# A change to a kernel

A Trainium2 kernel in raw Bass. Each change is traced through the code before it is run; then its result is given, and at the end why.

## The inputs

From the reference program:

~~~python
kernel_name = 'mk_decoder_postln_d1_seqx_r8_9e42a9'
~~~

The reference program's inputs, by name, type and shape:

~~~text
x: float32 [8, 128, 512]
ctx_4096: float32 [8, 128, 512]
L0_attn_scales_q: float32 [4, 4096]
L0_attn_scales_k: float32 [4, 1024]
L0_attn_scales_v: float32 [4, 1024]
L0_attn_scales_o: float32 [32, 512]
L0_attn_qw_q: int32 [512, 4096]
L0_attn_qw_k: int32 [512, 1024]
L0_attn_qw_v: int32 [512, 1024]
L0_attn_qw_o: int32 [4096, 512]
L0_xattn_Wq: float32 [512, 512]
L0_xattn_bq: float32 [512]
L0_xattn_Wk: float32 [512, 512]
L0_xattn_bk: float32 [512]
L0_xattn_Wv: float32 [512, 512]
L0_xattn_bv: float32 [512]
L0_ffn_weight: float32 [512, 512]
L0_ffn_lora_A: float32 [8, 512, 16]
L0_ffn_lora_B: float32 [8, 16, 512]
L0_ffn_gw1: float32 [32, 512]
L0_ffn_gb1: float32 [32]
L0_ffn_ln_gamma: float32 [32]
L0_ffn_ln_beta: float32 [32]
L0_ffn_gw2: float32 [8, 32]
L0_ffn_gb2: float32 [8]
~~~

## The kernel

This version passes the check below. Parts that the changes do not touch are left out, as marked.

~~~python
from contextlib import ExitStack
import numpy as np
import concourse.bass as bass
from concourse import mybir
F32 = mybir.dt.float32
F32R = mybir.dt.float32r
BF16 = mybir.dt.bfloat16
I32 = mybir.dt.int32
U32 = mybir.dt.uint32
ALU = mybir.AluOpType
ACT = mybir.ActivationFunctionType
AX = mybir.AxisListType
P = 128
NB = 8
T = NB * P
D = 512
KC = D // P
NKV = 8
QPK = 4
NT = 2 + QPK
HALF = T // 2
# ... lines 22 to 24 left out
NEG = -3.0e38
# ... lines 26 to 32 left out
CAPACITY = float(int(3.0 * T / E))
# ... lines 34 to 40 left out
ROPE_TILES = [0, 2, 3, 4, 5]
ARENA = 32768
HEADS_AT = 20480
OUTS = QPK * KC
RING = 3
LAST = 2 * NKV - 1
# ... lines 47 to 53 stand in the diff
        return
    eng.wait_ge(sem, value)
def build(nc, t, out):
    with ExitStack() as ctx:
        def sb(name, shape, dt=F32):
            return ctx.enter_context(nc.sbuf_tensor(name, shape, dt))
        def sem(name):
            return ctx.enter_context(nc.semaphore(name))
        with ExitStack() as first:
            x_hi = first.enter_context(nc.sbuf_tensor("x_hi", [P, KC, T], F32R))
            x_lo = first.enter_context(nc.sbuf_tensor("x_lo", [P, KC, T], F32R))
        late = sb("late", [P, 2 * KC * T])
        with ExitStack() as first:
            w_sb = first.enter_context(nc.sbuf_tensor("w_sb", [P, NT, KC, P], F32R))
        w_area = sb("w_area", [P, NT * KC * P])
        y = sb("y", [P, NB, D])
        consts = sb("consts", [P, 6, P])
        ident = consts[:, 0, :]
        ident_b = sb("ident_b", [P, P], BF16)
# ... lines 73 to 78 stand in the diff
            heads_lo = first.enter_context(nc.sbuf_tensor("heads_lo", [P, 2, QPK, HALF], F32R))
        arena = sb("arena", [P, ARENA])
        at = [0]
        def carve(*shape, base=None):
# ... lines 83 to 94 left out
        w_int = carve(NT * KC * P).bitcast(I32).rearrange("p (c g n) -> p c g n", c=NT, g=KC)
        wo_int = carve(QPK * D).bitcast(I32).rearrange("p (h n) -> p h n", h=QPK)
        q_t = carve(QPK, T)
        k_t = carve(T)
        v_sb = carve(NB, P)
        raw = carve(RING, HALF)
        turned = carve(2, HALF)
        raw_cos = carve(2, HALF)
        probs = carve(2, QPK, P)
        probs_t = carve(2, QPK, P)
        out_part = carve(2, HALF)
        scales = carve(NKV * NT * KC)
        out_scales = carve(NKV * OUTS)
        assert at[0] <= HEADS_AT, at[0]
        def scale_of(j, c, g):
            return scales[:, bass.ds((NT * KC) * j + (KC * c + g), 1)]
# ... lines 111 to 114 left out
        mask = consts[:, 1, :]
        def cos_of(c):
            return consts[:, 2 if c == 0 else 4, :]
        def sin_of(c):
            return consts[:, 3 if c == 0 else 5, :]
        def by_tile(v):
            return v.rearrange("p (b q) -> p b q", q=P)
        def every_tile(v):
            return v.unsqueeze(1).broadcast_to([P, BPH, P])
        x_stage = q_t
        raw_first = carve(NT, HALF, base=HEADS_AT)
        turned_first = carve(len(ROPE_TILES), HALF)
        cos_first = carve(len(ROPE_TILES), HALF)
# ... lines 128 to 133 left out
        x2_t = carve(KC, T)
        q2_t = carve(KC, T, base=16384)
        v2 = carve(NB, D, base=20480)
        wv2 = carve(KC, D, base=24576)
        ctx_t = carve(KC, T, base=28672)
        x_max = late[:, 0:XH * P]
        x_sum = w_area[:, 0:XH * P]
        k2_t = late[:, 3072:3072 + KC * T].rearrange("p (a b) -> p a b", b=T)
        att_t = late[:, XH * P:XH * P + 2 * D].rearrange("p (s n) -> p s n", s=2)
        bias_v = late[:, 3072 + KC * T:3072 + KC * T + D]
# ... lines 144 to 147 left out
        x3_t = carve(KC, T, base=16384)
# ... lines 149 to 157 left out
        tmp_t = carve_late(T)
        hid_t = carve_late(T)
# ... lines 160 to 175 left out
        assert late_at[0] <= 2 * KC * T
# ... lines 177 to 179 left out
        params = sb("params", [P, 3 * GH + E + E])
# ... lines 181 to 185 left out
        gw2_t = sb("gw2_t", [GH, E])
        bias_qk = sb("bias_qk", [P, 2 * KC])
        ones = sb("ones", [P, P])
        minus_half = sb("minus_half", [P, NB])
        stats = sb("stats", [P, NB, 6])
        mean_var = sb("mean_var", [P, NB, 2])
        var_eps = sb("var_eps", [P, NB])
        rstd = sb("rstd", [P, NB])
# ... lines 194 to 200 stand in the diff
        consts_in = sem("consts_in")
        x_in = [[sem(f"x_{half}_{g}_in") for g in range(KC)] for half in range(2)]
        w_first_in = [sem(f"w_first_{c}_in") for c in range(NT)]
        y_in = sem("y_in")
        scales_in = sem("scales_in")
# ... lines 206 to 211 stand in the diff
        w_ready = sem("w_ready")
        wo_ready = sem("wo_ready")
        group_done = sem("group_done")
        act_scaled = sem("act_scaled")
        dve_scaled = sem("dve_scaled")
        turned_in = [sem("turned_even_in"), sem("turned_odd_in")]
        first_turned_in = [sem(f"first_turned_{i}_in") for i in range(len(ROPE_TILES))]
        first_cos_done = [sem(f"first_cos_{i}_done") for i in range(len(ROPE_TILES))]
        first_sin_done = [sem(f"first_sin_{i}_done") for i in range(len(ROPE_TILES))]
        cos_done = sem("cos_done")
        sin_done = sem("sin_done")
        rotated = sem("rotated")
# ... lines 224 to 292 left out
        GROUPS = NT * KC
        RT = len(ROPE_TILES)
# ... lines 295 to 299 left out
        def wait_out_read(eng, p, u):
            if out_by_act(u):
                wait(eng, out_scaled, KC * p + u // KC + 1)
            else:
                wait(eng, out_added, DVE_TILES * QPK * p + dve_index(u) + 1)
        def scaled_count(p, c, g):
            if p == 0:
                return FIRST_SUMS.index(f"{c}.{g}") + 1
# ... lines 308 to 324 stand in the diff
            return product_bank(f"O{u}")
        def wait_turn_bank(f, name):
            at, body = TURNS.index(name) - 1, f
            while body >= -1:
# ... lines 329 to 333 left out
                if TURNS[at] != "V" and body >= 0:
                    wait(nc.tensor, probs_t_ready, BPH * body + int(TURNS[at][1:]) + 1)
                    return
# ... lines 337 to 345 stand in the diff
                if at < 0:
                    at, body = at + len(PRODUCTS), body - 1
                    continue
# ... lines 349 to 352 left out
                if kind == "G" and body == LAST and u // KC in K2_TILES and u % KC == 0:
                    wait(nc.tensor, proj2_copied, K2_TILES.index(u // KC) + 1)
                    return
                if kind == "O" and body >= 1:
                    wait_out_read(nc.tensor, body - 1, u)
# ... lines 358 to 366 stand in the diff
            if layer == 1:
                return banks[5]
            return banks[5 + b % 2] if b < BPH else banks[3]
        def proj2_bank(i):
            if i < BPH:
                return product_bank(f"G{KC * K2_TILES[i]}")
            return banks[i % 3]
        def rope_index(p, c):
            return RT * (p - 1) + ROPE_TILES.index(c)
        def wait_ring(eng, p, c):
            if p == 0:
                return
            if c == RING + 1:
                wait(eng, v_turned, p + 1)
            elif c >= RING:
                wait(eng, cos_done, rope_index(p, c - RING) + 1)
                wait(eng, sin_done, rope_index(p, c - RING) + 1)
            elif p > 1:
                wait(eng, cos_done, rope_index(p - 1, c + RING) + 1)
                wait(eng, sin_done, rope_index(p - 1, c + RING) + 1)
        @block.sync
        def _(sp):
            def load_x(half, g):
                sp.dma_start(x_stage[:, g, half * HALF:(half + 1) * HALF],
                             t["x_t"][:, g, half * HALF:(half + 1) * HALF]).then_inc(x_in[half][g], 16)
            def load_first_w(c):
                sp.dma_start(w_int[:, c], t["qkv"][0][:, c]).then_inc(w_first_in[c], 16)
            load_x(0, 0)
            load_first_w(0)
# ... lines 396 to 405 stand in the diff
                    wait(sp, wo_ready, QPK * j)
                if k < QPK:
                    sp.dma_start(wo_int[:, k, :], t["o"][j][:, k, :]).then_inc(wo_in, 16)
            def load_w_pieces(j, tiles):
                if 0 in tiles:
                    wait(sp, w_ready, NT * j)
                for c in tiles:
                    sp.dma_start(w_int[:, c], t["qkv"][j][:, c]).then_inc(w_in, 16)
            def turn(p, c):
                wait(sp, dve_scaled, summed_count(p, c))
                i = rope_index(p, c)
                if i > 1:
                    wait(sp, rotated, RT + i - 1)
                for a, b in ((0, 64), (64, 0)):
                    sp.dma_start(turned[a:a + 64, i % 2, :], raw[b:b + 64, c % RING, :]).then_inc(turned_in[i % 2], 16)
            def turn_first(c):
                wait(sp, dve_scaled, summed_count(0, c))
                i = ROPE_TILES.index(c)
# ... lines 424 to 432 stand in the diff
            load_w_pieces(1, range(NT))
            sp.dma_start(out_scales[:, :], t["o_scales"]).then_inc(out_scales_in, 16)
            sp.dma_start(bias_qk[:, :], t["bias_qk"]).then_inc(params_in, 16)
# ... lines 436 to 438 left out
            def first_phase(j):
                for k, c in enumerate(ROPE_TILES):
# ... lines 441 to 443 left out
            def second_phase(j):
                for k, c in enumerate(ROPE_TILES):
# ... lines 446 to 454 left out
            sp.wait_ge(w_ready, NT * NKV)
            sp.dma_start(wk2[:, :, :], t["wk2"]).then_inc(k2_in, 16)
            first_phase(NKV - 1)
            sp.wait_ge(wo_ready, QPK * NKV)
            sp.dma_start(wq2[:, :, :], t["wq2"]).then_inc(q2_in, 16)
            sp.wait_ge(group_done, GROUPS * 2 * NKV)
# ... lines 461 to 472 left out
        def _(pool):
            def convert(c):
                nc.gpsimd.tensor_scalar(w_sb[:, c], w_int[:, c], -ZERO, 1.0, ALU.add, ALU.mult).then_inc(w_ready, 1)
            def times_cos(p, c):
                i = rope_index(p, c)
                wait(pool, dve_scaled, summed_count(p, c))
                if i > 1:
                    wait(pool, rotated, RT + i - 1)
                nc.gpsimd.tensor_tensor(by_tile(raw_cos[:, i % 2, :]), by_tile(raw[:, c % RING, :]), every_tile(cos_of(c)),
                                        ALU.mult).then_inc(cos_done, 1)
            def times_sin(p, c):
                i = rope_index(p, c)
                wait(pool, turned_in[i % 2], 32 * (i // 2 + 1))
                nc.gpsimd.tensor_tensor(by_tile(turned[:, i % 2, :]), by_tile(turned[:, i % 2, :]), every_tile(sin_of(c)),
                                        ALU.mult).then_inc(sin_done, 1)
            def rotate(p, c):
                i = rope_index(p, c)
                wait(pool, cos_done, i + 1)
                wait(pool, sin_done, i + 1)
                wait(pool, scored, BPH * (p - 1))
                half = p % 2
                dst = (k_t if c == 0 else q_t[:, c - 2, :])[:, half * HALF:(half + 1) * HALF]
                nc.gpsimd.tensor_tensor(dst, raw_cos[:, i % 2, :], turned[:, i % 2, :], ALU.add).then_inc(rotated, 1)
            def add_part(p, u):
# ... lines 497 to 500 left out
                nc.gpsimd.tensor_tensor(dst, by_tile(out_part[:, k % 2, :]), dst, ALU.add).then_inc(part_added, 1)
            def phase(f):
                project = f < LAST
                load = project and f % 2 == 0
                def cosine(c):
                    if project:
                        times_cos(f + 1, c)
                def sine(c):
                    if project:
                        times_sin(f + 1, c)
                def total(c):
                    if project:
                        rotate(f + 1, c)
                def weights(c):
                    if load and f // 2 + 1 < NKV:
                        wait(pool, w_in, 16 * NT * (f // 2 + 1))
                        wait(pool, group_done, GROUPS * (f + 1) + KC * (c + 1))
# ... lines 518 to 524 left out
                sine(0)
                weights(1)
                total(0)
# ... lines 528 to 530 left out
                sine(2)
                outs(7)
                cosine(3)
                total(2)
                weights(3)
                sine(3)
                total(3)
                cosine(4)
# ... lines 539 to 546 stand in the diff
                outs(15)
            pool.wait_ge(consts_in, 16)
            def first_cos(c):
                i = ROPE_TILES.index(c)
                wait(pool, dve_scaled, summed_count(0, c))
                nc.gpsimd.tensor_tensor(by_tile(cos_first[:, i, :]), by_tile(raw_first[:, c, :]),
                                        every_tile(cos_of(c)), ALU.mult).then_inc(first_cos_done[i], 1)
            def first_sin(c):
                i = ROPE_TILES.index(c)
                wait(pool, first_turned_in[i], 32)
                nc.gpsimd.tensor_tensor(by_tile(turned_first[:, i, :]), by_tile(turned_first[:, i, :]),
                                        every_tile(sin_of(c)), ALU.mult).then_inc(first_sin_done[i], 1)
            def first_total(c):
                i = ROPE_TILES.index(c)
                wait(pool, first_cos_done[i], 1)
                wait(pool, first_sin_done[i], 1)
# ... lines 563 to 570 stand in the diff
            first_total(2)
            first_cos(4)
            phase(0)
            pool.wait_ge(y_in, 16 * BPH)
# ... lines 575 to 580 left out
            def inverse_deviation(layer, first, count):
                nonlocal groups
                groups += 1
                pool.wait_ge(tile_stats, layer * NB + first + count)
                nc.gpsimd.tensor_scalar(var_eps[:, first:first + count], mean_var[:, first:first + count, 1], EPS, 1.0,
                                        ALU.add, ALU.mult).then_inc(eps_added, 1)
                pool.wait_ge(eps_added, groups)
                nc.gpsimd.tensor_tensor(rstd[:, first:first + count], var_eps[:, first:first + count],
                                        minus_half[:, 0:count], ALU.pow).then_inc(rstd_ready, 1)
# ... lines 590 to 597 left out
            for first, count in LN_GROUPS[1]:
                inverse_deviation(1, first, count)
            pool.wait_ge(gate_var, 1)
            nc.gpsimd.tensor_tensor(g_rstd, g_var, minus_half[:, :], ALU.pow).then_inc(gate_rstd, 1)
            for first, count in LN_GROUPS[2]:
                inverse_deviation(2, first, count)
        @block.scalar
        def _(act):
            def cut_x(half, g):
                act.wait_ge(x_in[half][g], 16)
                nc.scalar.activation(x_hi[:, g, half * HALF:(half + 1) * HALF],
                                     x_stage[:, g, half * HALF:(half + 1) * HALF], ACT.Copy).then_inc(x_hi_ready, 1)
            def first_weights(c):
                act.wait_ge(w_first_in[c], 16)
                nc.scalar.activation(w_sb[:, c], w_int[:, c], ACT.Copy, bias=-ZERO).then_inc(w_ready, 1)
            cut_x(0, 0)
            first_weights(0)
            for g in range(1, KC):
# ... lines 616 to 622 stand in the diff
            def exps(n):
                s = n % 2
                wait(act, max_done, n + 1)
                wait(act, probs_turned, n - 1)
                for h in range(QPK):
# ... lines 628 to 631 left out
            def seed_mask(n):
                s = n % 2
                wait(act, exp_done, n - 1)
                nc.scalar.activation(score_ps[s].rearrange("p (h k) -> p h k", k=P),
                                     mask.unsqueeze(1).broadcast_to([P, QPK, P]), ACT.Copy).then_inc(mask_seeded, 1)
            def normalise(n):
                s = n % 2
                wait(act, inv_ready, n + 1)
                for h in range(QPK):
                    last = nc.scalar.activation(probs[:, s, h, :], probs[:, s, h, :], ACT.Copy, scale=row_inv[:, s, h:h + 1])
                last.then_inc(probs_ready, 1)
            def copy_probs(n):
# ... lines 644 to 646 left out
                nc.scalar.activation(probs_t[:, s, :, :].rearrange("p h q -> p (h q)"), turn_ps[:, :],
                                     ACT.Copy).then_inc(probs_t_ready, 1)
            def copy_heads(n):
                p, b = n // BPH, n % NB
                half, q = b // BPH, slice((b % BPH) * P, (b % BPH + 1) * P)
                wait(act, pv_done, n + 1)
                wait(act, out_done, OUTS * (p - 1))
                nc.scalar.activation(heads_hi[:, half, :, q], pv_ps.rearrange("p (h q) -> p h q", q=P),
                                     ACT.Copy).then_inc(heads_hi_ready, 1)
            def scale_out(p, u):
# ... lines 657 to 659 left out
                nc.scalar.activation(out_part[:, k % 2, :], out_bank(p, u), ACT.Copy,
                                     scale=out_scale_of(p // 2, u)).then_inc(out_scaled, 1)
            def copy_v(p):
# ... lines 663 to 665 left out
                nc.scalar.activation(v_sb[:, half * BPH:(half + 1) * BPH, :].rearrange("p b d -> p (b d)"),
                                     turn_ps[:, :], ACT.Copy).then_inc(v_ready, 1)
            def copy_k2(i):
                n, half = i % KC, i // (2 * KC)
                act.wait_ge(proj2_done, i + 1)
                nc.scalar.activation(k2_t[:, n, half * HALF:(half + 1) * HALF], proj2_bank(i), ACT.Identity,
                                     bias=bias_qk[:, 4 + n:5 + n]).then_inc(proj2_copied, 1)
            def convert_wo(j, h):
                wait(act, wo_in, 16 * QPK * (j + 1))
                wait(act, out_done, OUTS * (2 * j - 1) + KC * (h + 1))
                nc.scalar.activation(wo_sb[:, h, :], wo_int[:, h, :], ACT.Copy, bias=-ZERO).then_inc(wo_ready, 1)
            def phase(f):
                n = BPH * f
                def scale_groups(c):
                    if f < LAST:
                        scale_group(f + 1, c)
                    elif c in K2_TILES:
                        copy_k2(K2_TILES.index(c))
# ... lines 684 to 736 left out
                copy_head(2)
                copy_turned(3)
                seed(5)
# ... lines 740 to 764 stand in the diff
                phase(f)
            act.wait_ge(params_in, 48)
            phase(LAST)
            def copy_y(b):
                act.wait_ge(y_turned, b + 1)
                nc.scalar.activation(y[:, b, :], turn_y_bank(b), ACT.Copy).then_inc(y_ready, 1)
            def copy_x_t(layer, b, dst):
                act.wait_ge(x_turned, layer * NB + b + 1)
                nc.scalar.activation(dst[:, :, b * P:(b + 1) * P],
                                     turn2_bank(layer, b).rearrange("p (c q) -> p c q", c=KC), ACT.Copy).then_inc(x_t_ready, 1)
            def copy_q2(i):
                n, half = i % KC, i // (2 * KC + KC)
                act.wait_ge(proj2_done, i + 1)
                nc.scalar.activation(q2_t[:, n, half * HALF:(half + 1) * HALF], proj2_bank(i), ACT.Identity,
                                     bias=bias_qk[:, n:n + 1]).then_inc(proj2_copied, 1)
            def copy_scores2(b):
                act.wait_ge(scored2, b + 1)
                nc.scalar.activation(xs[:, SLOT[b], :], ps[:, 4 * (b % 2):4 * (b % 2) + 4, :].rearrange("p a n -> p (a n)"),
                                     ACT.Copy).then_inc(scores2_copied, 1)
            def exps2(b):
                act.wait_ge(shifted2, b + 1)
                nc.scalar.activation(xs[:, SLOT[b], :], xs[:, SLOT[b], :], ACT.Exp, scale=XSCALE).then_inc(exp2_done, 1)
            def seed_bias(b):
                i = 4 * KC + b
                wait(act, proj2_copied, i - 2)
                nc.scalar.activation(proj2_bank(i), bias_v, ACT.Copy).then_inc(bias_seeded, 1)
            def copy_v2(b):
                i = 4 * KC + b
                act.wait_ge(proj2_done, i + 1)
                nc.scalar.activation(v2[:, b, :], proj2_bank(i), ACT.Copy).then_inc(proj2_copied, 1)
# ... lines 795 to 806 left out
            wait(act, part_added, QPK * 2 * NKV)
# ... lines 808 to 829 left out
            nc.scalar.activation(x_c, x_c, ACT.Exp, scale=XSCALE).then_inc(factor2_ready, 1)
# ... lines 831 to 842 left out
            def copy_att(b):
                act.wait_ge(pv2_done, b + 1)
                wait(act, att_turned, b - 1)
                nc.scalar.activation(att_t[:, b % 2, :], att_bank(b), ACT.Copy).then_inc(att_copied, 1)
# ... lines 847 to 857 left out
            for k in range(2):
                act.wait_ge(hid_turned, 1)
                nc.scalar.activation(hid_t[0:GH, k * 512:(k + 1) * 512], banks[6 + k][0:GH, :], ACT.Copy).then_inc(hid_t_ready, 1)
            act.wait_ge(diff_ready, 1)
            nc.scalar.activation(g_e2, g_diff, ACT.Exp).then_inc(e2_ready, 1)
            for k in range(2):
                act.wait_ge(tmp_turned, 1)
                nc.scalar.activation(tmp_t[:, k * 512:(k + 1) * 512], banks[6 + k], ACT.Copy).then_inc(tmp_t_ready, 1)
        @block.vector
        def _(dve):
            def cut_x(half, g):
                part = slice(half * HALF, (half + 1) * HALF)
# ... lines 870 to 882 stand in the diff
                nc.vector.scalar_tensor_tensor(acc, group_bank(p, KC * c + g), scale_of(p // 2, c, g), acc,
                                               ALU.mult, ALU.add).then_inc(dve_scaled, 1)
            def maxima(n):
# ... lines 886 to 893 left out
            def cut_heads(n):
                b = n % NB
                half, q = b // BPH, slice((b % BPH) * P, (b % BPH + 1) * P)
# ... lines 897 to 899 left out
            def add_out(p, u):
                i = DVE_TILES * QPK * p + dve_index(u)
                wait(dve, out_done, OUTS * p + u + 1)
                wait(dve, out_added, i + 1 - DVE_TILES)
# ... lines 904 to 909 stand in the diff
                    if f < LAST:
                        for g in groups:
                            add_group(f + 1, c, g)
# ... lines 913 to 916 left out
                def maximum(s):
                    if f >= 0:
                        maxima(n + s)
# ... lines 920 to 922 left out
                def cut(s):
                    if f >= 0:
                        cut_heads(n + s)
# ... lines 926 to 933 stand in the diff
                inv(0)
                maximum(1)
                add_groups(2, 1, 2, 3)
                outs(2)
                maximum(2)
# ... lines 939 to 947 left out
                maximum(3)
# ... lines 949 to 951 left out
                inv(3)
                cut(1)
                add_groups(5, 2, 3)
# ... lines 955 to 960 stand in the diff
                i = ROPE_TILES.index(c)
                wait(dve, dve_scaled, summed_count(0, c))
                nc.vector.tensor_tensor(by_tile(cos_first[:, i, :]), by_tile(raw_first[:, c, :]),
                                        every_tile(cos_of(c)), ALU.mult).then_inc(first_cos_done[i], 1)
            def first_sin(c):
                i = ROPE_TILES.index(c)
                wait(dve, first_turned_in[i], 32)
                nc.vector.tensor_tensor(by_tile(turned_first[:, i, :]), by_tile(turned_first[:, i, :]),
                                        every_tile(sin_of(c)), ALU.mult).then_inc(first_sin_done[i], 1)
            def first_total(c):
                i = ROPE_TILES.index(c)
                wait(dve, first_cos_done[i], 1)
# ... lines 973 to 990 stand in the diff
            first_total(4)
            first_sin(5)
            first_total(5)
# ... lines 994 to 999 left out
            def layernorm_stats(layer, first, count, after=None, value=0):
                for b in range(first, first + count):
# ... lines 1002 to 1005 left out
                for b in range(first, first + count):
                    dve.wait_ge(stats_done, layer * NB + b + 1)
                    nc.vector.bn_aggr(mean_var[:, b, :], stats[:, b, :]).then_inc(tile_stats, 1)
            def layernorm_apply(layer, first, count):
# ... lines 1010 to 1012 left out
                dve.wait_ge(tile_stats, layer * NB + first + count)
                for b in range(first, first + count):
                    nc.vector.tensor_scalar(y[:, b, :], y[:, b, :], mean_var[:, b, 0:1], rstd[:, b:b + 1],
                                            ALU.subtract, ALU.mult).then_inc(normed, 1)
# ... lines 1017 to 1028 left out
            for first, count in LN_GROUPS[0][2:]:
                layernorm_stats(0, first, count, y_ready)
                layernorm_apply(0, first, count)
# ... lines 1032 to 1037 left out
            def over_groups(v):
                return v.unsqueeze(1).broadcast_to([P, 16, P])
# ... lines 1040 to 1076 left out
            def weigh(b):
                nc.vector.tensor_tensor(by_group(xs[:, SLOT[b], :]), by_group(xs[:, SLOT[b], :]), over_groups(x_r[b // BPH]),
                                        ALU.mult).then_inc(weights2_ready, 1)
            def add_attended(b):
                dve.wait_ge(att_turned, b + 1)
                nc.vector.tensor_tensor(y[:, b, :].rearrange("p (d h) -> p d h", h=XH),
                                        banks[7].rearrange("p (h d) -> p d h", h=XH),
                                        y[:, b, :].rearrange("p (d h) -> p d h", h=XH), ALU.add).then_inc(attended2, 1)
            def add_main(b):
                dve.wait_ge(main_done, b + 1)
                nc.vector.tensor_tensor(y[:, b, :], banks[3 + b % 2], y[:, b, :], ALU.add).then_inc(main_added, 1)
# ... lines 1088 to 1113 left out
            def first_products(k):
                count = min(3, NB - 3 * k)
                return ps[:, k, 0:count * (GH + ER)].rearrange("p (b c) -> p b c", b=count), slice(3 * k, 3 * k + count), count
            for k in range(3):
                products, tiles, count = first_products(k)
                dve.wait_ge(hidden_done, tiles.stop)
                ins = nc.vector.tensor_tensor(hid[:, tiles, :], products[:, :, 0:GH],
                                              gb1_b.unsqueeze(1).broadcast_to([P, count, GH]), ALU.add)
            then(ins)
            then(nc.vector.tensor_reduce(g_mean, hid, AX.X, ALU.add))
            then(nc.vector.tensor_scalar(g_mean, g_mean, 1.0 / GH, None, ALU.mult))
            then(nc.vector.tensor_tensor(hid, hid, across(g_mean, GH), ALU.subtract))
            then(nc.vector.tensor_tensor(hid_sq, hid, hid, ALU.mult))
            then(nc.vector.tensor_reduce(g_var, hid_sq, AX.X, ALU.add))
            nc.vector.tensor_scalar(g_var, g_var, 1.0 / GH, EPS, ALU.mult, ALU.add).then_inc(gate_var, 1)
            add_main(0)
            dve.wait_ge(gate_rstd, 1)
            then(nc.vector.tensor_tensor(hid, hid, across(g_rstd, GH), ALU.mult))
            then(nc.vector.tensor_tensor(hid, hid, tiles_of(gamma_b, GH), ALU.mult))
            then(nc.vector.tensor_tensor(hid, hid, tiles_of(beta_b, GH), ALU.add))
# ... lines 1134 to 1137 left out
            then(nc.vector.tensor_tensor(gates, banks[5][:, 0:NB * E].rearrange("p (b e) -> p b e", e=E), tiles_of(gb2_b, E), ALU.add))
# ... lines 1139 to 1152 left out
            then(nc.vector.tensor_scalar(g_den, g_e2, 1.0, None, ALU.add))
            then(nc.vector.reciprocal(g_top[:, :, 0], g_den))
            then(nc.vector.tensor_tensor(g_top[:, :, 1], g_e2, g_top[:, :, 0], ALU.mult))
            dve.wait_ge(onehot_ready, 2)
            for k in range(2):
                ins = nc.vector.tensor_tensor(gated[:, :, k * E:(k + 1) * E], onehot[:, :, k * E:(k + 1) * E],
                                              across(g_top[:, :, k], E), ALU.mult)
            then(ins)
            dve.wait_ge(counted, 1)
            then(nc.vector.tensor_scalar(allowed, banks[5][:, 64:64 + 2 * E], CAPACITY, ALPHA, ALU.is_le, ALU.mult))
            then(nc.vector.tensor_tensor(gated, gated, tiles_of(allowed, 2 * E), ALU.mult))
            then(nc.vector.tensor_tensor(w_exp, gated[:, :, 0:E], gated[:, :, E:2 * E], ALU.add))
            for k in range(3):
                products, tiles, count = first_products(k)
                nc.vector.tensor_tensor(tmp[:, tiles, :].rearrange("p b (e r) -> p b e r", r=R),
                                        products[:, :, GH:].rearrange("p b (e r) -> p b e r", r=R),
                                        w_exp[:, tiles, :].unsqueeze(3).broadcast_to([P, count, E, R]),
                                        ALU.mult).then_inc(tmp_ready, 1)
            add_main(4)
            for k, (first, count) in enumerate(LN_GROUPS[2]):
                for b in range(first, first + count):
                    if b < APART:
                        dve.wait_ge(lora_done, b + 1)
                        dve.wait_ge(main_added, b + 1)
                        nc.vector.tensor_tensor(y[:, b, :], banks[b % 3], y[:, b, :], ALU.add).then_inc(lora_added, 1)
# ... lines 1178 to 1181 left out
                dve.wait_ge(lora_added, min(first + count, APART))
                if first + count > APART:
                    dve.wait_ge(main_added, first + count)
                layernorm_stats(2, first, count)
                if k > 0:
                    layernorm_apply(2, *LN_GROUPS[2][k - 1])
            layernorm_apply(2, *LN_GROUPS[2][-1])
        @block.tensor
# ... lines 1190 to 1196 stand in the diff
                u, half = KC * c + g, p % 2
                wait_product_bank(p - 1, f"G{u}")
                for k, part in enumerate((x_hi, x_lo)):
                    mm = nc.tensor.matmul(group_bank(p, u), w_sb[:, c, g, :],
                                          part[:, g, half * HALF:(half + 1) * HALF],
                                          start=(k == 0), stop=(k == 1))
                mm.then_inc(group_done, 1)
            def scores(n):
                b, s = n % NB, n % 2
                wait(pe, mask_seeded, n - 1)
                if n % BPH == 0:
                    wait(pe, rotated, RT * (n // BPH + 1))
                if n < 2:
                    nc.tensor.matmul(score_ps[s][:, :], ident_b[:, :], mask_b[:, :, :].rearrange("p h k -> p (h k)"),
                                     start=True, stop=False)
                for h in range(QPK):
                    mm = nc.tensor.matmul(score_ps[s][:, h * P:(h + 1) * P], q_t[:, h, b * P:(b + 1) * P],
                                          k_t[:, b * P:(b + 1) * P], start=False, stop=(n >= 2 or h == QPK - 1),
                                          skip_group_check=(n >= 2))
                mm.then_inc(scored, 1)
            def turn_probs(n):
                s, p = n % 2, n // BPH
                wait(pe, probs_ready, n + 1)
                wait_turn_bank(p, f"T{n % BPH}")
                for h in range(QPK):
                    mm = nc.tensor.transpose(turn_ps[:, h * P:(h + 1) * P], probs[:, s, h, :], ident)
                mm.then_inc(probs_turned, 1)
# ... lines 1224 to 1229 stand in the diff
            def weigh_v(n):
                s, b = n % 2, n % NB
                wait(pe, probs_t_ready, n + 1)
                wait(pe, heads_ready, n)
# ... lines 1234 to 1237 left out
            def project_out(p, u):
# ... lines 1239 to 1241 left out
                if nt == 0:
                    wait(pe, wo_ready, QPK * (p // 2) + h + 1)
                wait_product_bank(p + 1, f"O{u}")
                for k, part in enumerate((heads_hi, heads_lo)):
                    mm = nc.tensor.matmul(out_bank(p, u), wo_sb[:, h, nt * P:(nt + 1) * P], part[:, half, h, :],
                                          start=(k == 0), stop=(k == 1))
                mm.then_inc(out_done, 1)
            def channels_by_token(i, w, src):
                nt, half = i % KC, i // (2 * KC)
                for g in range(KC):
                    mm = nc.tensor.matmul(proj2_bank(i), w[:, g, nt * P:(nt + 1) * P], src[:, g, half * HALF:(half + 1) * HALF],
                                          start=(g == 0), stop=(g == KC - 1))
                mm.then_inc(proj2_done, 1)
            def phase(f):
                n = BPH * f
                def groups(c, *which):
                    for g in which:
                        if f < LAST:
                            project(f + 1, c, g)
                        elif g == 0 and c in K2_TILES:
                            wait_product_bank(f, f"G{KC * c}")
                            channels_by_token(K2_TILES.index(c), wk2, ctx_t)
# ... lines 1264 to 1267 left out
                def score(s):
                    if f >= 0:
                        scores(n + s)
# ... lines 1271 to 1276 left out
                def weigh(s):
                    if f >= 0:
                        weigh_v(n + s)
# ... lines 1280 to 1287 stand in the diff
                groups(2, 0)
                score(1)
                groups(2, 1, 2)
                turn_values()
                groups(2, 3)
                score(2)
# ... lines 1294 to 1303 left out
                score(3)
# ... lines 1305 to 1310 left out
                groups(5, 2, 3)
                outs(12)
                weigh(2)
# ... lines 1314 to 1328 stand in the diff
            pe.wait_ge(ctx_in, 16 * KC)
            phase(LAST)
            def turn_x(layer, b):
# ... lines 1332 to 1336 left out
                bank = turn2_bank(layer, b)
                for g in range(KC):
                    mm = nc.tensor.transpose(bank[:, g * P:(g + 1) * P], y[:, b, g * P:(g + 1) * P], ident)
                mm.then_inc(x_turned, 1)
            def turn_y(b):
                last = LAST + b // BPH
                pe.wait_ge(out_added, DVE_TILES * QPK * last)
                pe.wait_ge(part_added, QPK * last)
                wait(pe, y_ready, b - 1 if b < BPH else b)
                for nt in range(KC):
                    mm = nc.tensor.transpose(turn_y_bank(b)[:, nt * P:(nt + 1) * P], y[:, b, nt * P:(nt + 1) * P], ident)
# ... lines 1348 to 1351 left out
            def scores2(b):
                wait(pe, scores2_copied, b - 1)
                tokens = slice(b * P, (b + 1) * P)
                for n in range(KC):
                    for i in range(4):
                        rows = slice(XD * i, XD * i + XD)
                        mm = nc.tensor.matmul(banks[4 * (b % 2) + i][:, n * P:(n + 1) * P],
# ... lines 1359 to 1388 left out
            pe.wait_ge(out_added, DVE_TILES * QPK * 2 * NKV)
            pe.wait_ge(part_added, QPK * 2 * NKV)
# ... lines 1391 to 1519 left out
def constants():
# ... lines 1521 to 1525 left out
    mask = np.where(d[None, :] <= d[:, None], 0.0, NEG).astype(np.float32)
# ... lines 1527 to 1571 left out
~~~

## The check

Each version is built for the chip and then run in the instruction-level simulator with its race detector on. The run must end, and the outputs must be finite and agree with the reference within bounds. A version can fail by a data race, a semaphore race, a deadlock, NaN or inf, wrong values, a read of memory that it has not written, or a refusal by the build. The simulator fills memory that was never written with NaN and refuses most reads of bytes that still belong to an earlier tile.

## Change 1, to the kernel above

~~~diff
--- before.py
+++ after.py
@@ -47,7 +47,8 @@
 PRODUCTS = (
     "G0 G1 G2 O0 G3 G4 G5 G6 O1 G7 G8 G9 G10 G11 O2 O3 O4 O5 G12 O6 O7 O8 G13 G14 G15 O9 G16 G17 G18 G19 G20 "
     "G21 O10 O11 G22 G23 O12 O13 O14 O15").split()
-FIRST_SUMS = "0.1 0.2 1.1 0.3 1.2 2.1 1.3 2.2 3.1 2.3 3.2 4.1 3.3 4.2 5.1 4.3 5.2 5.3".split()
+FIRST_TILES = [0, 2, 3, 4, 5, 1]
+FIRST_SUMS = "0.1 0.2 2.1 0.3 2.2 3.1 2.3 3.2 4.1 3.3 4.2 5.1 4.3 5.2 1.1 5.3 1.2 1.3".split()
 TURNS = "V T0 T1 T2 T3".split()
 def wait(eng, sem, value):
     if isinstance(value, int) and value <= 0:
@@ -73,6 +74,7 @@
         mask_b = sb("mask_b", [P, QPK, P], BF16)
         small = sb("small", [P, 512])
         wo_sb = sb("wo_sb", [P, QPK, D], F32R)
+        minus_ident = sb("minus_ident", [P, P], F32R)
         with ExitStack() as first:
             first.enter_context(nc.sbuf_tensor("before_heads", [P, HEADS_AT], F32))
             heads_hi = first.enter_context(nc.sbuf_tensor("heads_hi", [P, 2, QPK, HALF], F32R))
@@ -194,7 +196,7 @@
         ps = ctx.enter_context(nc.psum_tensor("ps", [P, 8, 512], F32))
         banks = [ps[:, i, :] for i in range(8)]
         product_ps = [banks[0], banks[1], banks[2], banks[7]]
-        first_ps = [0, 1, 2, 7, 3, 4, 6]
+        first_ps = [0, 1, 2, 7, 3, 4]
         score_ps = banks[3:5]
         turn_ps = banks[5]
         pv_ps = banks[6]
@@ -206,6 +208,8 @@
         w_in = sem("w_in")
         out_scales_in = sem("out_scales_in")
         wo_in = sem("wo_in")
+        idle_ready = sem("idle_ready")
+        x_cut = sem("x_cut")
         mask_ready = sem("mask_ready")
         x_hi_ready = sem("x_hi_ready")
         x_lo_ready = sem("x_lo_ready")
@@ -308,17 +312,21 @@
             return (GROUPS - NT) * p + (KC - 1) * c + g
         def summed_count(p, c):
             return scaled_count(p, c, KC - 1)
+        def place(p, c):
+            return FIRST_TILES.index(c) if p == 0 else c
         def product_bank(name):
             return product_ps[PRODUCTS.index(name) % 4]
+        def first_bank(u):
+            return first_ps[(KC * place(0, u // KC) + u % KC) % len(first_ps)]
         def group_bank(p, u):
             if p == 0:
-                return banks[first_ps[u % len(first_ps)]]
+                return banks[first_bank(u)]
             return product_bank(f"G{u}")
         def raw_of(p, c):
             return raw_first[:, c, :] if p == 0 else raw[:, c % RING, :]
         def wait_group_read(eng, p, u):
             if u % KC == 0:
-                wait(eng, act_scaled, NT * p + u // KC + 1)
+                wait(eng, act_scaled, NT * p + place(p, u // KC) + 1)
             else:
                 wait(eng, dve_scaled, scaled_count(p, u // KC, u % KC))
         def out_bank(p, u):
@@ -337,9 +345,10 @@
                 at -= 1
         def wait_product_bank(f, name):
             if f == -1:
-                u = int(name[1:]) - len(first_ps)
-                if u >= 0:
-                    wait_group_read(nc.tensor, 0, u)
+                u = int(name[1:])
+                before = KC * place(0, u // KC) + u % KC - len(first_ps)
+                if before >= 0:
+                    wait_group_read(nc.tensor, 0, KC * FIRST_TILES[before // KC] + before % KC)
                 return
             at, body = PRODUCTS.index(name) - 4, f
             while body >= 0:
@@ -358,9 +367,12 @@
                     return
                 at -= 4
             bank = (0, 1, 2, 7)[PRODUCTS.index(name) % 4]
-            wait_group_read(nc.tensor, 0, max(u for u in range(GROUPS) if first_ps[u % len(first_ps)] == bank))
+            places = [KC * c + g for c in FIRST_TILES for g in range(KC)]
+            wait_group_read(nc.tensor, 0, [u for u in places if first_bank(u) == bank][-1])
         def att_bank(b):
             return banks[6 if b % 2 == 0 else 4]
+        def x_cut_bank(g):
+            return banks[6 if g % 2 == 0 else 5]
         def turn_y_bank(b):
             return banks[3 + b % 2] if b < BPH else banks[3]
         def turn2_bank(layer, b):
@@ -396,10 +408,10 @@
             for g in range(1, KC):
                 load_x(0, g)
             sp.dma_start(scales[:, :], t["qkv_scales"]).then_inc(scales_in, 16)
-            load_first_w(1)
             load_first_w(2)
+            load_first_w(3)
             sp.dma_start(consts[:, :, :], t["consts"]).then_inc(consts_in, 16)
-            for c in range(3, NT):
+            for c in FIRST_TILES[3:]:
                 load_first_w(c)
             def load_wo_piece(j, k):
                 if k == 0:
@@ -424,9 +436,12 @@
                 for a, b in ((0, 64), (64, 0)):
                     sp.dma_start(turned_first[a:a + 64, i, :], raw_first[b:b + 64, c, :]).then_inc(first_turned_in[i], 16)
             turn_first(0)
-            for g in range(KC):
-                load_x(1, g)
-            for c in ROPE_TILES[1:]:
+            load_x(1, 0)
+            load_x(1, 1)
+            turn_first(2)
+            load_x(1, 2)
+            load_x(1, 3)
+            for c in ROPE_TILES[2:]:
                 turn_first(c)
             for k in range(QPK):
                 load_wo_piece(0, k)
@@ -539,8 +554,9 @@
                 sine(4)
                 cosine(5)
                 total(4)
-                sine(5)
-                total(5)
+                if f > 0:
+                    sine(5)
+                    total(5)
                 outs(11)
                 weights(4)
                 weights(5)
@@ -563,8 +579,8 @@
                 dst = (k_t if c == 0 else q_t[:, c - 2, :])[:, 0:HALF]
                 nc.gpsimd.tensor_tensor(dst, cos_first[:, i, :], turned_first[:, i, :], ALU.add).then_inc(rotated, 1)
             first_cos(0)
+            first_cos(2)
             first_sin(0)
-            first_cos(2)
             first_total(0)
             first_sin(2)
             first_cos(3)
@@ -616,7 +632,7 @@
                 cut_x(0, g)
             act.wait_ge(scales_in, 16)
             def scale_group(p, c):
-                wait(act, group_done, GROUPS * p + KC * c + 1)
+                wait(act, group_done, GROUPS * p + KC * place(p, c) + 1)
                 wait_ring(act, p, c)
                 nc.scalar.activation(raw_of(p, c), group_bank(p, KC * c), ACT.Copy,
                                      scale=scale_of(p // 2, c, 0)).then_inc(act_scaled, 1)
@@ -740,25 +756,33 @@
                 outs(15)
                 weights(3)
                 copy_head(3)
-            first_weights(1)
+            def copy_x_lo(g):
+                act.wait_ge(x_cut, g + 1)
+                nc.scalar.activation(x_lo[:, g, HALF:], x_cut_bank(g), ACT.Copy).then_inc(x_lo_ready, 1)
+            first_weights(2)
             scale_group(0, 0)
-            first_weights(2)
-            scale_group(0, 1)
-            act.wait_ge(consts_in, 16)
-            nc.scalar.activation(ident_b[:, :], ident, ACT.Copy).then_inc(mask_ready, 1)
             first_weights(3)
             scale_group(0, 2)
             first_weights(4)
+            act.wait_ge(consts_in, 16)
+            nc.scalar.activation(minus_ident[:, :], ident, ACT.Copy, scale=-1.0).then_inc(mask_ready, 1)
             scale_group(0, 3)
             first_weights(5)
+            nc.scalar.activation(ident_b[:, :], ident, ACT.Copy).then_inc(mask_ready, 1)
+            scale_group(0, 4)
+            first_weights(1)
+            cut_x(1, 0)
+            scale_group(0, 5)
+            cut_x(1, 1)
+            scale_group(0, 1)
+            cut_x(1, 2)
+            copy_x_lo(0)
+            cut_x(1, 3)
+            copy_x_lo(1)
+            nc.scalar.activation(mask_b[:, :, :], mask.unsqueeze(1).broadcast_to([P, QPK, P]), ACT.Copy).then_inc(mask_ready, 1)
+            copy_x_lo(2)
+            copy_x_lo(3)
             copy_v(0)
-            scale_group(0, 4)
-            cut_x(1, 0)
-            cut_x(1, 1)
-            scale_group(0, 5)
-            cut_x(1, 2)
-            cut_x(1, 3)
-            nc.scalar.activation(mask_b[:, :, :], mask.unsqueeze(1).broadcast_to([P, QPK, P]), ACT.Copy).then_inc(mask_ready, 1)
             phase(0)
             act.wait_ge(out_scales_in, 16)
             for f in range(1, LAST):
@@ -870,13 +894,14 @@
                 dve.wait_ge(x_hi_ready, KC * half + g + 1)
                 nc.vector.tensor_tensor(x_lo[:, g, part], x_stage[:, g, part], x_hi[:, g, part].bitcast(F32),
                                         ALU.subtract).then_inc(x_lo_ready, 1)
+            nc.vector.memset(mask_b[:, :, :], 0.0).then_inc(idle_ready, 1)
             for g in range(KC):
                 cut_x(0, g)
             dve.wait_ge(scales_in, 16)
             def add_group(p, c, g):
-                wait(dve, group_done, GROUPS * p + KC * c + g + 1)
+                wait(dve, group_done, GROUPS * p + KC * place(p, c) + g + 1)
                 if g == 1:
-                    wait(dve, act_scaled, NT * p + c + 1)
+                    wait(dve, act_scaled, NT * p + place(p, c) + 1)
                 else:
                     wait(dve, dve_scaled, scaled_count(p, c, g - 1))
                 acc = raw_of(p, c)
@@ -904,6 +929,17 @@
                 dst = y_of(p % 2, u % KC)
                 nc.vector.scalar_tensor_tensor(dst, by_tile(out_bank(p, u)), out_scale_of(p // 2, u), dst,
                                                ALU.mult, ALU.add).then_inc(out_added, 1)
+            def last_rope_tile():
+                c = ROPE_TILES[-1]
+                i = rope_index(1, c)
+                dve.wait_ge(turned_in[i % 2], 32 * (i // 2 + 1))
+                nc.vector.tensor_tensor(by_tile(turned[:, i % 2, :]), by_tile(turned[:, i % 2, :]), every_tile(sin_of(c)),
+                                        ALU.mult).then_inc(sin_done, 1)
+                dve.wait_ge(cos_done, i + 1)
+                dve.wait_ge(sin_done, i + 1)
+                dve.wait_ge(rotated, RT + i)
+                nc.vector.tensor_tensor(q_t[:, c - 2, HALF:], raw_cos[:, i % 2, :], turned[:, i % 2, :],
+                                        ALU.add).then_inc(rotated, 1)
             def phase(f):
                 n = BPH * f
                 def add_groups(c, *groups):
@@ -926,8 +962,11 @@
                 add_groups(0, 1, 2)
                 outs(0)
                 add_groups(0, 3)
+                if f == 0:
+                    maximum(0)
                 add_groups(1, 1)
-                maximum(0)
+                if f != 0:
+                    maximum(0)
                 add_groups(1, 2)
                 outs(1)
                 add_groups(1, 3)
@@ -955,6 +994,8 @@
                 cut(2)
                 outs(12, 13, 14)
                 cut(3)
+                if f == 0:
+                    last_rope_tile()
             def first_sum(name):
                 add_group(0, int(name[0]), int(name[2]))
             def first_cos(c):
@@ -973,18 +1014,9 @@
                 wait(dve, first_sin_done[i], 1)
                 nc.vector.tensor_tensor(q_t[:, c - 2, 0:HALF], cos_first[:, i, :], turned_first[:, i, :],
                                         ALU.add).then_inc(rotated, 1)
-            for name in FIRST_SUMS[:13]:
+            for name in FIRST_SUMS:
                 first_sum(name)
-            cut_x(1, 0)
-            first_sum("4.2")
-            first_sum("5.1")
-            cut_x(1, 1)
-            first_sum("4.3")
-            first_sum("5.2")
-            cut_x(1, 2)
-            first_sum("5.3")
             first_sin(3)
-            cut_x(1, 3)
             first_total(3)
             first_cos(5)
             first_sin(4)
@@ -1190,7 +1222,7 @@
         def _(pe):
             def project(p, c, g):
                 if p % 2 == 0 and g == 0:
-                    wait(pe, w_ready, NT * (p // 2) + c + 1)
+                    wait(pe, w_ready, NT * (p // 2) + place(p, c) + 1)
                 if p < 2 and c == 0:
                     wait(pe, x_hi_ready, KC * p + g + 1)
                     wait(pe, x_lo_ready, KC * p + g + 1)
@@ -1224,6 +1256,8 @@
             def turn_v(p):
                 wait(pe, dve_scaled, summed_count(p, 1))
                 wait_turn_bank(p - 1, "V")
+                if p == 0:
+                    wait(pe, x_lo_ready, 2 * KC)
                 for i in range(BPH):
                     mm = nc.tensor.transpose(turn_ps[:, i * P:(i + 1) * P], raw_of(p, 1)[:, i * P:(i + 1) * P], ident)
                 mm.then_inc(v_turned, 1)
@@ -1280,8 +1314,11 @@
                 groups(0, 0, 1, 2)
                 outs(0)
                 groups(0, 3)
+                if f == 0:
+                    score(0)
                 groups(1, 0, 1)
-                score(0)
+                if f != 0:
+                    score(0)
                 groups(1, 2)
                 outs(1)
                 groups(1, 3)
@@ -1314,15 +1351,31 @@
                 turn(3)
                 outs(13, 14, 15)
                 weigh(3)
-            for c in range(4):
+            def stay_busy(count):
+                for _ in range(count):
+                    nc.tensor.matmul(banks[6], mask_b[:, 0, :], mask_b[:, :, :].rearrange("p h k -> p (h k)"),
+                                     start=True, stop=True)
+            def cut_x(g):
+                pe.wait_ge(x_hi_ready, KC + g + 1)
+                wait(pe, x_lo_ready, KC + g - 1)
+                part = slice(HALF, T)
+                nc.tensor.matmul(x_cut_bank(g), ident, x_stage[:, g, part], start=True, stop=False)
+                nc.tensor.matmul(x_cut_bank(g), minus_ident[:, :], x_hi[:, g, part], start=False, stop=True).then_inc(x_cut, 1)
+            pe.wait_ge(idle_ready, 1)
+            stay_busy(8)
+            for g in range(3):
+                project(0, 0, g)
+            stay_busy(2)
+            project(0, 0, 3)
+            for c in FIRST_TILES[1:]:
                 for g in range(KC):
                     project(0, c, g)
             pe.wait_ge(consts_in, 16)
+            pe.wait_ge(mask_ready, 2)
+            for g in range(KC):
+                cut_x(g)
             turn_v(0)
-            for c in range(4, NT):
-                for g in range(KC):
-                    project(0, c, g)
-            pe.wait_ge(mask_ready, 2)
+            pe.wait_ge(mask_ready, 3)
             for f in range(LAST):
                 phase(f)
             pe.wait_ge(k2_in, 16)
~~~

### Trace

1. The hunks in order.
- FIRST_TILES and FIRST_SUMS reorder phase-zero tiles to 0, 2, 3, 4, 5, 1.
- `minus_ident` is added, 512 bytes per partition.
- `first_ps` drops bank 6.
- Semaphores `idle_ready` and `x_cut` are added.
- `place`, `first_bank`, `wait_group_read` and `wait_product_bank` are remapped, and `x_cut_bank` uses banks 6 and 5.
- SP load and turn order changes.
- Pool skips `sine(5)`/`total(5)` at f=0 and swaps `first_cos(2)` with `first_sin(0)`.
- ACT reorders its prologue, adds `minus_ident` and adds `copy_x_lo`.
- DVE gets a memset of `mask_b`, `place`, `last_rope_tile`, an earlier `maximum(0)`, and loses `cut_x(1, g)`.
- PE gets `stay_busy`, `cut_x`, an earlier `score(0)` and new waits.

2. Do the six banks still recycle safely? Positions run 0..23. Position 6 (2.2) waits for position 0 through `act_scaled` 1. Position 13 (4.1) waits for position 7 (2.3), which is sum 7. Position 21 (1.1) waits for position 15 (4.3), sum 13. DVE adds 0.3 before 3.1 needs position 3's bank, 2.3 before 4.1, 3.3 before 5.1, and 4.3 before 1.1. No circular wait appears. In phase 0 the last users are: bank 0 position 18, bank 1 position 19, bank 2 position 20, bank 7 position 21. Banks 3 and 4 end with 1.2 and 1.3, and `turn_v(0)` waits for `dve_scaled` 18, before any score. The remapping holds.

3. Weights: ACT converts 0, 2, 3, 4, 5, 1 and `project` waits for `place + 1`, so `w_ready` 6 covers tile 1. ACT's `scale_group` order is the same list. For p=2 `place` returns c, matching Pool's converts. Agreement throughout.

4. `stay_busy` reads `mask_b` after `idle_ready` 1, so the bytes are zeros. ACT rewrites `mask_b` after `copy_x_lo(1)`, which waits for `x_cut` 2. The Trainium skill's TensorE page states that matmuls complete in program order, so the earlier reads are over. The memset is ordered through the same chain. Bank 6 has only PE as a user until `x_cut` 1.

5. PE `cut_x(g)`: `x_hi_ready` 5+g covers `x_stage` loaded and `x_hi` cut. `mask_ready` 2 covers `minus_ident`, and `consts_in` covers `ident`. The first pair is F32 with F32, the second F32R with F32R. Both write one bank of 512 fp32 columns, start then stop, giving x - x_hi. For g=2, `x_lo_ready` 5 shows `copy_x_lo(0)` has read bank 6; for g=3, 6 covers bank 5. `turn_v(0)` waits for 8 before using bank 5. `x_lo_ready` is raised by DVE up to 4 and then by ACT. PE required 4 in `project(0, 0, 3)` before its first `x_cut`, so ACT's raises are ordered after DVE's.

6. Is `x_stage` half 1 overwritten while PE reads it? `q_t` half 1 is written by rotations of p=1, which need `dve_scaled` for p=1 and therefore `group_done` from matmuls after `cut_x`. Closed. The ACT stream gives no loop: `cut_x(1, 0)` and `cut_x(1, 1)` need loads that SP issues after sum 4; loads 2 and 3 follow sum 7, already reachable.

7. `score(0)` moves before `groups(1, 0, 1)` and `maximum(0)` before `add_groups(1, 1)`. It needs `rotated` 5, all from prologue totals; these need no later PE work. DVE's `maximum(0)` follows 0.3, whose group PE issues before the score. No deadlock.

8. `last_rope_tile`: c=5, i=4. DVE waits `turned_in[0]` ≥ 96, multiplies `turned[:, 0]`, raises `sin_done`, and only then waits `cos_done` ≥ 5, `sin_done` ≥ 5 and `rotated` ≥ 9. Data check: even turns are i=0, 2, 4, so 96 is right. The next reuse of `raw_cos` and `turned` slot 0 is i=6, behind `rotated` 10. The data accesses are covered.

9. Who else raises `sin_done`? Pool does, for i=0..3: `sine(4)` is i=3 and raises the fourth increment. Pool then runs `cosine(5)` and `total(4)`, which waits `sin_done` ≥ 4. Can DVE's increment count toward that 4? DVE's increment needs SP's `turn(1, 5)`, which waits `rotated` ≥ RT + 3 = 8. That is the five prologue totals plus i=0, 1, 2, with only three sine products implied. The fourth product, i=3, is not implied.

10. Other possible edges from Pool's i=3 product to DVE: `add_group(1, 5, g)` depends on ACT `scale_group(1, 5)`, whose `wait_ring` asks only `cos_done` 2 and `sin_done` 2. Tile 4 asks `v_turned` 2. Scores 1 to 3 need `rotated` 5, so maxima and `cut(3)` bring nothing newer from Pool. The middle lines of SP's phase are left out, but the only printed SP helpers wait on `wo_ready`, `w_ready`, `dve_scaled` and `rotated`. A `w_ready` value of 12 before the turn would have hung the old code, since Pool then converted tiles 4 and 5 after `total(5)`. No printed edge orders the two increments.

11. Concrete schedule: `sin_done`=3 and Pool's i=3 multiply is still running; the `turned[:, 0]` DMA lands; DVE multiplies and raises it to 4. Pool's wait for 4 then passes and `rotate(1, 4)` may read `turned[:, 1]` unfinished. The Trainium skill's GPSIMD page says completion does not hold back the next Pool instruction, so Pool's program order gives no completion guarantee. The wait can be met by either increment. `rotated`, by contrast, is guarded: DVE waits for 9 before raising it to 10. `sin_done` for i=5 is also guarded, because DVE's p=2 sums follow this block.

12. Space: the printed large tensors total 207616 bytes with `minus_ident`: 32768+12288+16384+3072+256+1024+2048+8192+512+131072. That leaves about 5,200 of about 212,800 for small tensors. The visible small ones with known shapes are about 0.9 KiB; `params` and a few left-out lines prevent an exact sum. The growth is only 512 bytes.

13. Ranking: the unordered `sin_done` increments from Pool i=3 and DVE i=4, with Pool's wait for 4 between them, are a property of the program's ordering and do not depend on timing for a race detector. The other changes close. The forecast is a semaphore race in phase 0.

Verdict before the run: it fails with a semaphore race (chance of passing: 20 in 100).

### Result

The version failed with a semaphore race.

~~~text
SemaphoreRace: DVE (I-3825) increments semaphore 148:sin_done from 4 to 5 and is not ordered after Pool (I-575)'s wait for it >= 4, which can be met by Pool (I-569) (incremented it to 4) and also by this update: on hardware the wait may pass after either.
~~~

## Trying a fix

Steps 9 to 11 found it: I-3825 is the `sin_done` increment in `last_rope_tile` (i=4), I-569 is `sine(4)`, I-575 waits in `total(4)`. The repair can order DVE's increment after Pool's fourth; a DVE wait for `sin_done` 4 supplies exactly that.

~~~diff
--- before.py
+++ after.py
@@ -934,4 +934,5 @@
                 i = rope_index(1, c)
                 dve.wait_ge(turned_in[i % 2], 32 * (i // 2 + 1))
+                dve.wait_ge(sin_done, i)
                 nc.vector.tensor_tensor(by_tile(turned[:, i % 2, :]), by_tile(turned[:, i % 2, :]), every_tile(sin_of(c)),
                                         ALU.mult).then_inc(sin_done, 1)
~~~

DVE's increment becomes ordered after all four increments that Pool's wait counts, and likewise for ACT's later wait for 4. Pool raises `sin_done` to 4 before the `rotated` 9 that DVE already awaits, so no cycle is added. `cos_done` has one raiser, and `rotated` 10 stays guarded by 9. No space is added. The remaining risk is a second fault behind the first, likely only in left-out lines. Chance of passing: 86 in 100.

The patched version passed the check.

The run confirms that one wait, `dve.wait_ge(sin_done, i)`, closes the semaphore race and hides no second fault that the check finds; the patched version was not run on a chip. It cures the fault, since the increment now follows the four that Pool's wait counts. What it gives up is the overlap of DVE's last sine product with Pool's i=3 product. `last_rope_tile` stays on DVE, and the printed lines show no second place to mend.

## Why change 1 failed

The rule, from the simulator's semaphore check, is that an increment which a wait does not count, but which could meet it in place of one that it counts, must be ordered after that wait or after the increments that it counts. Before the change Pool was the only engine to raise `sin_done`, and it raised i=4 in `sine(5)`, after its own wait in `total(4)`.

Harm on a chip is likely none (not run). `rotate` reads only what Pool wrote, over all 128 partitions from start 0, and by the GPSIMD page each core starts the next instruction once it has finished its own share; the stale read that the page describes is of partitions that a different core wrote. ACT's later wait for 4, in `scale_group(2, 1)`, needs group G4, whose bank waits for a DVE sum that follows `last_rope_tile`.

The trace in hindsight. The forecast was right. Step 9 decided it, and step 10 looked for another edge and found none. Step 11 goes beyond its source in its consequence: "may read `turned[:, 1]` unfinished". Pool wrote those bytes over the same 128 partitions from start 0, so each core reads back its own finished share, and the stale read on the cited page is of another core's partitions. The wait can indeed pass early, but the stale read is not supported. The counts in steps 2, 5, 8 and 12 recompute. Step 10 rested on left-out lines of SP's phase, and step 12 could not form the full total. The message settles step 10's doubt. The patched version keeps the bank remap, `x_cut` and `minus_ident`, which settles step 12's doubt about space and clears those parts for the simulator.

To carry over. When one iteration's work moves to another engine but keeps the shared counter, check each wait for an earlier count: the new engine's increment must be ordered after that wait or after the increments that it counts, not merely after its own operands are ready.
